# Pair extraction moved to Vector-engine block transposes and packed copies, with a four-bank Gram rotation and a rescheduled tile pipeline

A Trainium2 kernel in raw Bass, reviewed for correctness before it was run.

## The reference

~~~python
import numpy as np
import jax
import jax.numpy as jnp
def _softmax(x, axis=-1):
    return jax.nn.softmax(x, axis=axis)
def _gelu(x):
    return jax.nn.gelu(x, approximate=True)
def _silu(x):
    return jax.nn.silu(x)
def _sigmoid(x):
    return jax.nn.sigmoid(x)
def _layernorm(x, axis=-1, eps=1e-05):
    m = jnp.mean(x, axis=axis, keepdims=True)
    v = jnp.var(x, axis=axis, keepdims=True)
    return (x - m) / jnp.sqrt(v + eps)
def _scatter_add(tgt, idx, src, axis=0):
    return tgt.at[idx].add(src)
def _segment_sum(src, seg, n):
    return jax.ops.segment_sum(src, seg, n)
kernel_name = 'mk_dlrm_tower_d1_rec_r8_99ea77'
def setup_inputs(seed: int=0):
    np.random.seed(seed)
    _w = jnp.asarray
    def _rec_inputs():
        import jax
        import jax.numpy as jnp
        _tk = jax.random.key(seed)
        ids = jnp.stack([jax.random.randint(jax.random.fold_in(_tk, 200 + f), (512,), 0, v, jnp.int32) for f, v in enumerate([1250, 12500, 1000, 1000, 1000, 1250, 12500, 125000, 12500, 1000, 1000, 1250, 12500, 12500, 1250, 1250, 1250, 1000, 1000, 1250, 1000, 12500, 1000, 1250, 1250, 1250])], axis=1)
        tbl_0 = 0.05 * jax.random.normal(jax.random.fold_in(_tk, 500 + 0), (1250, 128), jnp.float32)
        tbl_1 = 0.05 * jax.random.normal(jax.random.fold_in(_tk, 500 + 1), (12500, 128), jnp.float32)
        tbl_2 = 0.05 * jax.random.normal(jax.random.fold_in(_tk, 500 + 2), (1000, 128), jnp.float32)
        tbl_3 = 0.05 * jax.random.normal(jax.random.fold_in(_tk, 500 + 3), (1000, 128), jnp.float32)
        tbl_4 = 0.05 * jax.random.normal(jax.random.fold_in(_tk, 500 + 4), (1000, 128), jnp.float32)
        tbl_5 = 0.05 * jax.random.normal(jax.random.fold_in(_tk, 500 + 5), (1250, 128), jnp.float32)
        tbl_6 = 0.05 * jax.random.normal(jax.random.fold_in(_tk, 500 + 6), (12500, 128), jnp.float32)
        tbl_7 = 0.05 * jax.random.normal(jax.random.fold_in(_tk, 500 + 7), (125000, 128), jnp.float32)
        tbl_8 = 0.05 * jax.random.normal(jax.random.fold_in(_tk, 500 + 8), (12500, 128), jnp.float32)
        tbl_9 = 0.05 * jax.random.normal(jax.random.fold_in(_tk, 500 + 9), (1000, 128), jnp.float32)
        tbl_10 = 0.05 * jax.random.normal(jax.random.fold_in(_tk, 500 + 10), (1000, 128), jnp.float32)
        tbl_11 = 0.05 * jax.random.normal(jax.random.fold_in(_tk, 500 + 11), (1250, 128), jnp.float32)
        tbl_12 = 0.05 * jax.random.normal(jax.random.fold_in(_tk, 500 + 12), (12500, 128), jnp.float32)
        tbl_13 = 0.05 * jax.random.normal(jax.random.fold_in(_tk, 500 + 13), (12500, 128), jnp.float32)
        tbl_14 = 0.05 * jax.random.normal(jax.random.fold_in(_tk, 500 + 14), (1250, 128), jnp.float32)
        tbl_15 = 0.05 * jax.random.normal(jax.random.fold_in(_tk, 500 + 15), (1250, 128), jnp.float32)
        tbl_16 = 0.05 * jax.random.normal(jax.random.fold_in(_tk, 500 + 16), (1250, 128), jnp.float32)
        tbl_17 = 0.05 * jax.random.normal(jax.random.fold_in(_tk, 500 + 17), (1000, 128), jnp.float32)
        tbl_18 = 0.05 * jax.random.normal(jax.random.fold_in(_tk, 500 + 18), (1000, 128), jnp.float32)
        tbl_19 = 0.05 * jax.random.normal(jax.random.fold_in(_tk, 500 + 19), (1250, 128), jnp.float32)
        tbl_20 = 0.05 * jax.random.normal(jax.random.fold_in(_tk, 500 + 20), (1000, 128), jnp.float32)
        tbl_21 = 0.05 * jax.random.normal(jax.random.fold_in(_tk, 500 + 21), (12500, 128), jnp.float32)
        tbl_22 = 0.05 * jax.random.normal(jax.random.fold_in(_tk, 500 + 22), (1000, 128), jnp.float32)
        tbl_23 = 0.05 * jax.random.normal(jax.random.fold_in(_tk, 500 + 23), (1250, 128), jnp.float32)
        tbl_24 = 0.05 * jax.random.normal(jax.random.fold_in(_tk, 500 + 24), (1250, 128), jnp.float32)
        tbl_25 = 0.05 * jax.random.normal(jax.random.fold_in(_tk, 500 + 25), (1250, 128), jnp.float32)
        _rk = jax.random.fold_in(_tk, 7)
        r_dense_features = -0.000520686 + 1.00062 * jax.random.normal(jax.random.fold_in(_rk, 101), (512, 128), jnp.float32)
        W_top1 = 0.0405887 * jax.random.normal(jax.random.fold_in(_tk, 801), (607, 512), jnp.float32)
        W_top2 = 0.0441942 * jax.random.normal(jax.random.fold_in(_tk, 802), (512, 256), jnp.float32)
        W_top3 = 0.0625 * jax.random.normal(jax.random.fold_in(_tk, 803), (256, 1), jnp.float32)
        b_top1 = jnp.zeros((512,), jnp.float32)
        b_top2 = jnp.zeros((256,), jnp.float32)
        return (r_dense_features, ids, tbl_0, tbl_1, tbl_2, tbl_3, tbl_4, tbl_5, tbl_6, tbl_7, tbl_8, tbl_9, tbl_10, tbl_11, tbl_12, tbl_13, tbl_14, tbl_15, tbl_16, tbl_17, tbl_18, tbl_19, tbl_20, tbl_21, tbl_22, tbl_23, tbl_24, tbl_25, W_top1, b_top1, W_top2, b_top2, W_top3)
    r_dense_features, ids, tbl_0, tbl_1, tbl_2, tbl_3, tbl_4, tbl_5, tbl_6, tbl_7, tbl_8, tbl_9, tbl_10, tbl_11, tbl_12, tbl_13, tbl_14, tbl_15, tbl_16, tbl_17, tbl_18, tbl_19, tbl_20, tbl_21, tbl_22, tbl_23, tbl_24, tbl_25, W_top1, b_top1, W_top2, b_top2, W_top3 = _rec_inputs()
    def _L0_rec_setup():
        import jax, jax.numpy as jnp
        import numpy as np
        NUM_SPARSE = 26
        EMBED_DIM = 128
        BATCH = 2048
        key = jax.random.key(seed)
        k1, k2 = jax.random.split(key)
        dense_features = jax.random.normal(k1, (BATCH, EMBED_DIM), dtype=jnp.float32)
        sparse_features = jax.random.normal(k2, (BATCH, NUM_SPARSE, EMBED_DIM), dtype=jnp.float32)
        return {'dense_features': dense_features, 'sparse_features': sparse_features}
    _L0_rec_all = _L0_rec_setup()
    _L0_rec_in = {k: v for k, v in _L0_rec_all.items() if k in ()}
    del _L0_rec_all
    return {'r_dense_features': r_dense_features, 'ids': ids, 'tbl_0': tbl_0, 'tbl_1': tbl_1, 'tbl_2': tbl_2, 'tbl_3': tbl_3, 'tbl_4': tbl_4, 'tbl_5': tbl_5, 'tbl_6': tbl_6, 'tbl_7': tbl_7, 'tbl_8': tbl_8, 'tbl_9': tbl_9, 'tbl_10': tbl_10, 'tbl_11': tbl_11, 'tbl_12': tbl_12, 'tbl_13': tbl_13, 'tbl_14': tbl_14, 'tbl_15': tbl_15, 'tbl_16': tbl_16, 'tbl_17': tbl_17, 'tbl_18': tbl_18, 'tbl_19': tbl_19, 'tbl_20': tbl_20, 'tbl_21': tbl_21, 'tbl_22': tbl_22, 'tbl_23': tbl_23, 'tbl_24': tbl_24, 'tbl_25': tbl_25, 'W_top1': W_top1, 'b_top1': b_top1, 'W_top2': W_top2, 'b_top2': b_top2, 'W_top3': W_top3}
def reference(r_dense_features, ids, tbl_0, tbl_1, tbl_2, tbl_3, tbl_4, tbl_5, tbl_6, tbl_7, tbl_8, tbl_9, tbl_10, tbl_11, tbl_12, tbl_13, tbl_14, tbl_15, tbl_16, tbl_17, tbl_18, tbl_19, tbl_20, tbl_21, tbl_22, tbl_23, tbl_24, tbl_25, W_top1, b_top1, W_top2, b_top2, W_top3):
    import jax
    import jax.numpy as jnp
    def _L0_rec_ref(dense_features, sparse_features):
        import jax, jax.numpy as jnp
        import numpy as np
        NUM_SPARSE = 26
        EMBED_DIM = 128
        BATCH = 2048
        F = NUM_SPARSE + 1
        combined = jnp.concatenate([dense_features[:, None, :], sparse_features], axis=1)
        interactions = jnp.einsum('bfd,bgd->bfg', combined, combined)
        iu, ju = jnp.triu_indices(F, k=1)
        interactions_flat = interactions[:, iu, ju]
        return jnp.concatenate([dense_features, interactions_flat], axis=1)
    e = jnp.stack([tbl_0[ids[:, 0]], tbl_1[ids[:, 1]], tbl_2[ids[:, 2]], tbl_3[ids[:, 3]], tbl_4[ids[:, 4]], tbl_5[ids[:, 5]], tbl_6[ids[:, 6]], tbl_7[ids[:, 7]], tbl_8[ids[:, 8]], tbl_9[ids[:, 9]], tbl_10[ids[:, 10]], tbl_11[ids[:, 11]], tbl_12[ids[:, 12]], tbl_13[ids[:, 13]], tbl_14[ids[:, 14]], tbl_15[ids[:, 15]], tbl_16[ids[:, 16]], tbl_17[ids[:, 17]], tbl_18[ids[:, 18]], tbl_19[ids[:, 19]], tbl_20[ids[:, 20]], tbl_21[ids[:, 21]], tbl_22[ids[:, 22]], tbl_23[ids[:, 23]], tbl_24[ids[:, 24]], tbl_25[ids[:, 25]]], axis=1)
    z = _L0_rec_ref(r_dense_features, e)
    z = z.reshape(z.shape[0], -1)
    h = jnp.concatenate([z, r_dense_features], axis=1)
    h = jnp.maximum(h @ W_top1 + b_top1, 0.0)
    h = jnp.maximum(h @ W_top2 + b_top2, 0.0)
    y = h @ W_top3
    return y
_drawn_inputs = setup_inputs
def setup_inputs(seed=0):
    import zlib
    import numpy as np
    out = dict(_drawn_inputs(seed))
    spreads = {'b_top1': (0.0, 0.1), 'b_top2': (0.0, 0.1)}
    factors = {}
    for name, (base, spread) in spreads.items():
        noise = np.random.default_rng([zlib.crc32(name.encode()), seed]).standard_normal(out[name].shape)
        drawn = base * np.exp(spread * noise) if base else spread * noise
        out[name] = jnp.asarray(drawn.astype(out[name].dtype))
    for name, factor in factors.items():
        out[name] = (out[name] * factor).astype(out[name].dtype)
    return out
~~~

## The kernel before

This version passed the check below.

~~~python
import concourse.bass as bass
from concourse import mybir
from contextlib import ExitStack
P = 128
B, D = 512, 128
TABLES = 26
F = TABLES + 1
TILES = B // P
S, Q = 4, 32
BLOCK = 32
PER_DMA = P // BLOCK
BLOCKS = B // BLOCK
R = P // BLOCK
E = Q // R
ONEHOT = [2, 3, 4, 9, 10, 17]
NOH = len(ONEHOT)
OH_ROWS, OH_CHUNKS = 1000, 8
OH_K = OH_ROWS // OH_CHUNKS
GATHERED = [t for t in range(TABLES) if t not in ONEHOT]
NGA = len(GATHERED)
SLOTS = [t + 1 for t in ONEHOT] + [0] + [t + 1 for t in GATHERED]
DENSE_SLOT = NOH
DMAS = NGA // PER_DMA
GATHER_SLOT = DENSE_SLOT + 1
PARTS = [(0, 2), (2, DMAS)]
ROW_BUFS = R
FP = 32
G1 = F - 1
PAIRS = F * (F - 1) // 2
PAIR_CHUNKS = 3
PC = PAIRS // PAIR_CHUNKS
H1, H2 = 512, 256
M1, M2 = H1 // P, H2 // P
QB = 4
GB = Q // QB
RAW_BUFS, PART_BUFS, OH_BUFS = 3, 2, 8
ACT_CHUNK = OH_CHUNKS - 1
HALF = OH_CHUNKS // 2
def pair_at(g):
    return g * (g - 1) // 2
def tower(nc, ids_gather, table_start, ids_oh, dense, tables, gather_tables, w1_dense, w1_pairs, b1, w2, b2, w3, y):
    f32, f32r, i32 = mybir.dt.float32, mybir.dt.float32r, mybir.dt.int32
    ALU, ACT = mybir.AluOpType, mybir.ActivationFunctionType
    with ExitStack() as ctx:
        def sb(name, shape, dt=f32):
            return ctx.enter_context(nc.sbuf_tensor(name, shape, dt))
        def sem(name):
            return ctx.enter_context(nc.semaphore(name))
        ids_sb = sb("ids_sb", [P, BLOCKS, DMAS], i32)
        start_sb = sb("start_sb", [P, DMAS], i32)
        index = sb("index", [P, BLOCKS * DMAS], i32)
        ids_rep = sb("ids_rep", [P, NOH, B], i32)
        dense_sb = sb("dense_sb", [P, TILES, D])
        rows = sb("rows", [P, ROW_BUFS, DMAS, D])
        feat = sb("feat", [P, TILES, Q, S, FP])
        ident = sb("ident", [P, P])
        row_no_i = sb("row_no_i", [P, OH_CHUNKS], i32)
        row_no = sb("row_no", [P, OH_CHUNKS])
        minus_row_no = sb("minus_row_no", [P, 1])
        distance = sb("distance", [P, B])
        raw = sb("raw", [P, RAW_BUFS, OH_CHUNKS, D])
        hi = sb("hi", [P, PART_BUFS, OH_CHUNKS, D], f32r)
        lo = sb("lo", [P, PART_BUFS, OH_CHUNKS, D], f32r)
        onehot = sb("onehot", [P, OH_BUFS, B], f32r)
        gram = sb("gram", [P, Q, S, G1])
        pairs = sb("pairs", [Q, S, PAIRS])
        pairsT = sb("pairsT", [PC, PAIR_CHUNKS, P])
        wd = sb("wd", [P, 2, H1])
        wds = sb("wds", [P, H1])
        wp = sb("wp", [PC, PAIR_CHUNKS, H1])
        w2_sb = sb("w2_sb", [P, M1, H2])
        w3_sb = sb("w3_sb", [P, M2])
        b1_sb = sb("b1_sb", [P, M1])
        b2_sb = sb("b2_sb", [P, M2])
        h1 = sb("h1", [P, M1, P])
        h2 = sb("h2", [P, M2, P])
        y_sb = sb("y_sb", [1, B])
        ps = [ctx.enter_context(nc.psum_tensor(f"ps{i}", [P, 512], f32)) for i in range(8)]
        ps_feat = ps[0:2]
        ps_gram = ps[2:4]
        ps_pair = ps[4:6]
        ps_zt = ps[6]
        ps_mlp = ps[7]
        ids_landed, ids_oh_landed = sem("ids_landed"), [sem(f"ids_oh_landed{i}") for i in range(NOH)]
        dense_landed, w1_landed, w23_landed = sem("dense_landed"), sem("w1_landed"), sem("w23_landed")
        raw_landed = [sem(f"raw_landed{i}") for i in range(RAW_BUFS)]
        rows_landed = [[sem(f"rows_landed{h}_{j}") for j in range(len(PARTS))] for h in range(ROW_BUFS)]
        index_ready, dense_done, dense_out = sem("index_ready"), sem("dense_done"), sem("dense_out")
        distance_ready, onehot_ready_a = sem("distance_ready"), sem("onehot_ready_a")
        ident_ready, row_no_made, row_no_ready, pad_ready = (sem("ident_ready"), sem("row_no_made"),
                                                             sem("row_no_ready"), sem("pad_ready"))
        hi_ready, lo_ready, onehot_ready, onehot_used, lookup_out = (
            sem("hi_ready"), sem("lo_ready"), sem("onehot_ready"), sem("onehot_used"), sem("lookup_out"))
        feat_done, feat_out = sem("feat_done"), sem("feat_out")
        gram_done, gram_out_v, gram_out_a = sem("gram_done"), sem("gram_out_v"), sem("gram_out_a")
        pair_done, pair_out_v, pair_out_a = sem("pair_done"), sem("pair_out_v"), sem("pair_out_a")
        zt_done, zt_out, wds_ready = sem("zt_done"), sem("zt_out"), sem("wds_ready")
        h1a_done, h1b_done, h1a_out, h1b_out = sem("h1a_done"), sem("h1b_done"), sem("h1a_out"), sem("h1b_out")
        h2a_done, h2b_done, h2a_out, h2b_out = sem("h2a_done"), sem("h2b_done"), sem("h2a_out"), sem("h2b_out")
        y_done, y_out, y_stored = sem("y_done"), sem("y_out"), sem("y_stored")
        block = ctx.enter_context(nc.Block())
        @block.gpsimd
        def _(pool):
            pool.iota(row_no_i[:, :], pattern=[[1, OH_CHUNKS]], base=0,
                      channel_multiplier=OH_CHUNKS).then_inc(row_no_made, 1)
            pool.memset(ident[:, :], 0.0).then_inc(ident_ready, 1)
            pool.wait_ge(ident_ready, 1)
            pool.affine_select(out=ident[:, :], in_=ident[:, :], compare_op=ALU.not_equal, fill=1.0, base=0,
                               pattern=[[-1, P]], channel_multiplier=1).then_inc(ident_ready, 1)
            pool.wait_ge(index_ready, 1)
            def gather_tile(t):
                for slot in range(R):
                    if t:
                        pool.wait_ge(feat_done, (t - 1) * R * len(PARTS) + (slot + 1) * len(PARTS))
                    for j, (a, b) in enumerate(PARTS):
                        for m in range(a, b):
                            pool.indirect_dma_start(
                                out=rows[:, slot, m, :], out_offset=None, in_=gather_tables,
                                in_offset=bass.IndirectOffsetOnAxis(
                                    ap=index[:, (t * R + slot) * DMAS + m:(t * R + slot) * DMAS + m + 1], axis=0),
                            ).then_inc(rows_landed[slot][j], 16)
            for t in range(TILES):
                gather_tile(t)
        @block.sync
        def _(sp):
            sp.dma_start(ids_sb[:, :, :], ids_gather).then_inc(ids_landed, 16)
            sp.dma_start(start_sb[:, :], table_start).then_inc(ids_landed, 16)
            def load_ids(i):
                sp.dma_start(ids_rep[:, i, :], ids_oh[i, :].partition_broadcast(P)).then_inc(ids_oh_landed[i], 16)
            def load_table(i):
                src = tables[ONEHOT[i]].rearrange("(p c) d -> p c d", c=OH_CHUNKS)
                for a, b in ((0, 112), (112, OH_K)):
                    sp.dma_start(raw[a:b, i % RAW_BUFS], src[a:b]).then_inc(raw_landed[i % RAW_BUFS], 16)
            load_ids(0)
            load_table(0)
            load_ids(1)
            load_table(1)
            sp.dma_start(dense_sb[:, :, :], dense.rearrange("(t p) d -> p t d", p=P)).then_inc(dense_landed, 16)
            load_ids(2)
            load_table(2)
            for i in range(RAW_BUFS, NOH):
                load_ids(i)
            for i in range(RAW_BUFS, NOH):
                sp.wait_ge(lo_ready, 2 * (i - RAW_BUFS + 1))
                load_table(i)
            sp.dma_start(wd[:, :, :], w1_dense.rearrange("(k p) n -> p k n", p=P)).then_inc(w1_landed, 16)
            sp.dma_start(wp[:, :, :], w1_pairs.rearrange("(k p) n -> p k n", p=PC)).then_inc(w1_landed, 16)
            sp.dma_start(b1_sb[:, :], b1).then_inc(w1_landed, 16)
            sp.dma_start(w2_sb[:, :, :], w2.rearrange("(k p) n -> p k n", p=P)).then_inc(w23_landed, 16)
            sp.dma_start(w3_sb[:, :], w3).then_inc(w23_landed, 16)
            sp.dma_start(b2_sb[:, :], b2).then_inc(w23_landed, 16)
            sp.wait_ge(y_out, TILES)
            sp.dma_start(y.rearrange("b o -> o b"), y_sb[:, :]).then_inc(y_stored, 16)
            sp.wait_ge(y_stored, 16)
        @block.scalar
        def _(act):
            def high_part(i):
                act.wait_ge(raw_landed[i % RAW_BUFS], 32 * (i // RAW_BUFS + 1))
                if i >= PART_BUFS:
                    act.wait_ge(onehot_used, OH_CHUNKS * (i - PART_BUFS + 1))
                for c in (0, HALF):
                    nc.scalar.activation(hi[0:OH_K, i % PART_BUFS, c:c + HALF], raw[0:OH_K, i % RAW_BUFS, c:c + HALF],
                                         ACT.Copy).then_inc(hi_ready, 1)
            def lookup_evacuate(i):
                act.wait_ge(onehot_used, OH_CHUNKS * (i + 1))
                nc.scalar.activation(
                    feat[:, :, :, :, i].rearrange("d t (r e) s -> d (t r) s e", e=E),
                    ps_pair[i % 2][:, :].rearrange("d (k s e) -> d k s e", s=S, e=E), ACT.Copy).then_inc(lookup_out, 1)
            def dense_evacuate():
                act.wait_ge(dense_done, 1)
                nc.scalar.activation(
                    feat[:, :, :, :, DENSE_SLOT].rearrange("d t (r e) s -> d (t r) s e", e=E),
                    ps_zt[:, :].rearrange("d (k s e) -> d k s e", s=S, e=E), ACT.Copy).then_inc(dense_out, 1)
            def one_hot(i):
                n = i * OH_CHUNKS + ACT_CHUNK
                if i == 0:
                    act.wait_ge(row_no_ready, 2)
                act.wait_ge(ids_oh_landed[i], 16)
                if n >= OH_BUFS:
                    act.wait_ge(onehot_used, n - OH_BUFS + 1)
                nc.scalar.activation(distance[0:OH_K, :], ids_rep[0:OH_K, i], ACT.Abs,
                                     bias=minus_row_no[0:OH_K, :]).then_inc(distance_ready, 1)
                act.wait_ge(distance_ready, i + 1)
                nc.scalar.activation(onehot[0:OH_K, n % OH_BUFS], distance[0:OH_K, :], ACT.Relu, bias=1.0,
                                     scale=-1.0).then_inc(onehot_ready_a, 1)
            def feat_evacuate(k):
                t, r = divmod(k, R)
                for j, (a, b) in enumerate(PARTS):
                    act.wait_ge(feat_done, k * len(PARTS) + j + 1)
                    first = GATHER_SLOT + a * PER_DMA
                    nc.scalar.activation(
                        feat[:, t, r * E:(r + 1) * E, :, first:first + (b - a) * PER_DMA].rearrange("d e s f -> d f s e"),
                        ps_feat[j][:, 0:(b - a) * P].rearrange("d (f s e) -> d f s e", s=S, e=E),
                        ACT.Copy).then_inc(feat_out, 1)
            def gram_evacuate(t, k):
                act.wait_ge(gram_done, t * GB + k + 1)
                nc.scalar.activation(gram[:, k * QB:(k + 1) * QB].rearrange("p q s g -> p (q s g)"),
                                     ps_gram[1][:, 0:QB * S * G1], ACT.Copy).then_inc(gram_out_a, 1)
            def pair_evacuate(t, s):
                act.wait_ge(pair_done, t * S + s + 1)
                nc.scalar.activation(pairs[:, s, :], ps_pair[1][0:Q, 0:PAIRS], ACT.Copy).then_inc(pair_out_a, 1)
            def h1_first_half(t):
                act.wait_ge(h1a_done, t + 1)
                if t == 0:
                    act.wait_ge(w1_landed, 48)
                for m in range(M1 // 2):
                    last = nc.scalar.activation(h1[:, m, :], ps_mlp[:, m * P:(m + 1) * P], ACT.Relu,
                                                bias=b1_sb[:, m:m + 1])
                last.then_inc(h1a_out, 1)
            def h2_first_half(t):
                act.wait_ge(h2a_done, t + 1)
                if t == 0:
                    act.wait_ge(w23_landed, 48)
                nc.scalar.activation(h2[:, 0, :], ps_mlp[:, 0:P], ACT.Relu, bias=b2_sb[:, 0:1]).then_inc(h2a_out, 1)
            high_part(0)
            dense_evacuate()
            one_hot(0)
            high_part(1)
            for i in range(NOH):
                if i + 1 < NOH:
                    one_hot(i + 1)
                lookup_evacuate(i)
                if i + 2 < NOH:
                    high_part(i + 2)
                if i:
                    feat_evacuate(i - 1)
            for t in range(TILES):
                for r in range(R):
                    if t and r < 2:
                        feat_evacuate(t * R + r + 1)
                    if t and r == 2:
                        h1_first_half(t - 1)
                    if t and r == 3:
                        h2_first_half(t - 1)
                    gram_evacuate(t, 2 * r + 1)
                    if t and r == 2:
                        feat_evacuate(t * R + 3)
                if t and t + 1 < TILES:
                    feat_evacuate((t + 1) * R)
                for s in range(1, S, 2):
                    pair_evacuate(t, s)
            h1_first_half(TILES - 1)
            h2_first_half(TILES - 1)
        @block.vector
        def _(dve):
            def low_part(i, half):
                dve.wait_ge(hi_ready, 2 * i + half + 1)
                if i >= PART_BUFS:
                    dve.wait_ge(onehot_used, OH_CHUNKS * (i - PART_BUFS + 1))
                c = half * HALF
                nc.vector.tensor_tensor(lo[0:OH_K, i % PART_BUFS, c:c + HALF], raw[0:OH_K, i % RAW_BUFS, c:c + HALF],
                                        hi[0:OH_K, i % PART_BUFS, c:c + HALF].bitcast(f32),
                                        ALU.subtract).then_inc(lo_ready, 1)
            def one_hots(i, half):
                if half == 0:
                    dve.wait_ge(ids_oh_landed[i], 16)
                for c in range(half * HALF, (half + 1) * HALF):
                    if c == ACT_CHUNK:
                        continue
                    n = i * OH_CHUNKS + c
                    if n >= OH_BUFS:
                        dve.wait_ge(onehot_used, n - OH_BUFS + 1)
                    nc.vector.tensor_scalar(onehot[0:OH_K, n % OH_BUFS], ids_rep[0:OH_K, i],
                                            row_no[0:OH_K, c:c + 1], None, ALU.is_equal).then_inc(onehot_ready, 1)
            def gram_evacuate(t, k):
                dve.wait_ge(gram_done, t * GB + k + 1)
                nc.vector.tensor_copy(gram[:, k * QB:(k + 1) * QB].rearrange("p q s g -> p (q s g)"),
                                      ps_gram[0][:, 0:QB * S * G1]).then_inc(gram_out_v, 1)
            def pair_evacuate(t, s):
                dve.wait_ge(pair_done, t * S + s + 1)
                nc.vector.tensor_copy(pairs[:, s, :], ps_pair[0][0:Q, 0:PAIRS]).then_inc(pair_out_v, 1)
            def zt_evacuate(t):
                dve.wait_ge(zt_done, t + 1)
                nc.vector.tensor_copy(pairsT[:, :, :], ps_zt[0:PC, 0:PAIR_CHUNKS * P]
                                      .rearrange("p (c b) -> p c b", b=P)).then_inc(zt_out, 1)
            def h1_second_half(t):
                dve.wait_ge(h1b_done, t + 1)
                for m in range(M1 // 2, M1):
                    k = m - M1 // 2
                    last = nc.vector.tensor_scalar(h1[:, m, :], ps_zt[:, k * P:(k + 1) * P], b1_sb[:, m:m + 1], 0.0,
                                                   ALU.add, ALU.max)
                last.then_inc(h1b_out, 1)
            def h2_second_half(t):
                dve.wait_ge(h2b_done, t + 1)
                if t == 0:
                    dve.wait_ge(w23_landed, 48)
                nc.vector.tensor_scalar(h2[:, 1, :], ps_zt[:, 0:P], b2_sb[:, 1:2], 0.0,
                                        ALU.add, ALU.max).then_inc(h2b_out, 1)
            def y_evacuate(t):
                dve.wait_ge(y_done, t + 1)
                nc.vector.tensor_copy(y_sb[0:1, t * P:(t + 1) * P].rearrange("o (r s e) -> o s r e", r=R, s=S),
                                      ps_mlp[0:1, 0:P].rearrange("o (s r e) -> o s r e", s=S, r=R)).then_inc(y_out, 1)
            dve.wait_ge(row_no_made, 1)
            nc.vector.tensor_copy(row_no[:, :], row_no_i[:, :]).then_inc(row_no_ready, 1)
            dve.wait_ge(row_no_ready, 1)
            nc.vector.tensor_scalar(minus_row_no[:, :], row_no[:, ACT_CHUNK:ACT_CHUNK + 1], -1.0, None,
                                    ALU.mult).then_inc(row_no_ready, 1)
            dve.wait_ge(ids_landed, 32)
            nc.vector.tensor_tensor(index[:, :].rearrange("p (k m) -> p k m", m=DMAS), ids_sb[:, :, :],
                                    start_sb[:, :].unsqueeze(1).to_broadcast([P, BLOCKS, DMAS]),
                                    ALU.add).then_inc(index_ready, 1)
            for i in range(NOH):
                if i == 1:
                    nc.vector.memset(feat[:, :, :, :, F:FP].rearrange("d t q s f -> d (t q s) f"),
                                     0.0).then_inc(pad_ready, 1)
                for half in range(2):
                    one_hots(i, half)
                    low_part(i, half)
            dve.wait_ge(w1_landed, 48)
            nc.vector.tensor_tensor(wds[:, :], wd[:, 0, :], wd[:, 1, :], ALU.add).then_inc(wds_ready, 1)
            for t in range(TILES):
                for r in range(R):
                    if t and r == 2:
                        h1_second_half(t - 1)
                    if t and r == 3:
                        h2_second_half(t - 1)
                    gram_evacuate(t, 2 * r)
                if t:
                    y_evacuate(t - 1)
                for s in range(0, S, 2):
                    pair_evacuate(t, s)
                zt_evacuate(t)
            h1_second_half(TILES - 1)
            h2_second_half(TILES - 1)
            y_evacuate(TILES - 1)
        @block.tensor
        def _(pe):
            def lookup(i):
                if i >= 2:
                    pe.wait_ge(lookup_out, i - 1)
                for c in range(OH_CHUNKS):
                    if c % HALF == 0:
                        pe.wait_ge(hi_ready, 2 * i + c // HALF + 1)
                        pe.wait_ge(lo_ready, 2 * i + c // HALF + 1)
                    n = i * OH_CHUNKS + c
                    if c == ACT_CHUNK:
                        pe.wait_ge(onehot_ready_a, i + 1)
                    else:
                        pe.wait_ge(onehot_ready, i * (OH_CHUNKS - 1) + c + 1)
                    nc.tensor.matmul(ps_pair[i % 2][:, :], hi[0:OH_K, i % PART_BUFS, c], onehot[0:OH_K, n % OH_BUFS],
                                     start=(c == 0), stop=False)
                    last = nc.tensor.matmul(ps_pair[i % 2][:, :], lo[0:OH_K, i % PART_BUFS, c],
                                            onehot[0:OH_K, n % OH_BUFS], start=False, stop=(c == OH_CHUNKS - 1))
                    last.then_inc(onehot_used, 1)
            def dense_transpose():
                pe.wait_ge(dense_landed, 16)
                for t in range(TILES):
                    last = nc.tensor.transpose(ps_zt[:, t * P:(t + 1) * P], dense_sb[:, t, :], ident[:, :])
                last.then_inc(dense_done, 1)
            def feat_transpose(k):
                slot, use = k % ROW_BUFS, k // ROW_BUFS
                for j, (a, b) in enumerate(PARTS):
                    if k:
                        pe.wait_ge(feat_out, (k - 1) * len(PARTS) + j + 1)
                    pe.wait_ge(rows_landed[slot][j], 16 * (b - a) * (use + 1))
                    for m in range(a, b):
                        last = nc.tensor.transpose(ps_feat[j][:, (m - a) * P:(m - a + 1) * P], rows[:, slot, m, :],
                                                   ident[:, :])
                    last.then_inc(feat_done, 1)
            def gram_bank(t, k):
                n = t * GB + k
                if n >= 2:
                    pe.wait_ge((gram_out_v, gram_out_a)[n % 2], n // 2)
                for i in range(QB):
                    q = k * QB + i
                    last = nc.tensor.matmul(ps_gram[n % 2][:, i * S * G1:(i + 1) * S * G1],
                                            feat[:, t, q].rearrange("d s f -> d (s f)"), feat[:, t, q, :, 1:F],
                                            start=True, stop=True)
                last.then_inc(gram_done, 1)
            def pair_transpose(t, s):
                n = t * S + s
                if n >= 2:
                    pe.wait_ge((pair_out_v, pair_out_a)[n % 2], n // 2)
                for g in range(1, F):
                    last = nc.tensor.transpose(ps_pair[n % 2][0:Q, pair_at(g):pair_at(g) + g],
                                               gram[Q * s:Q * s + g, :, s, g - 1],
                                               ident[Q * s:Q * s + g, Q * s:Q * s + g])
                last.then_inc(pair_done, 1)
            def zt_transpose(t):
                pe.wait_ge(pair_out_v, 2 * (t + 1))
                pe.wait_ge(pair_out_a, 2 * (t + 1))
                if t:
                    pe.wait_ge(h2b_out, t)
                for s in range(S):
                    for c in range(PAIR_CHUNKS):
                        last = nc.tensor.transpose(ps_zt[0:PC, c * P + s * Q:c * P + (s + 1) * Q],
                                                   pairs[:, s, c * PC:(c + 1) * PC], ident[0:Q, 0:Q])
                last.then_inc(zt_done, 1)
            def layer1(t):
                if t == 0:
                    pe.wait_ge(wds_ready, 1)
                    pe.wait_ge(w1_landed, 48)
                pe.wait_ge(zt_out, t + 1)
                if t:
                    pe.wait_ge(y_out, t)
                dense_t = feat[:, t, :, :, DENSE_SLOT].rearrange("d q s -> d s q")
                for m in range(M1):
                    half, k = divmod(m, M1 // 2)
                    out = (ps_mlp, ps_zt)[half][:, k * P:(k + 1) * P]
                    nc.tensor.matmul(out, wds[:, m * P:(m + 1) * P], dense_t, start=True, stop=False)
                    for c in range(PAIR_CHUNKS):
                        last = nc.tensor.matmul(out, wp[:, c, m * P:(m + 1) * P], pairsT[:, c, :],
                                                start=False, stop=(c == PAIR_CHUNKS - 1))
                    if k == M1 // 2 - 1:
                        last.then_inc((h1a_done, h1b_done)[half], 1)
            def layer2(t):
                if t == 0:
                    pe.wait_ge(w23_landed, 48)
                pe.wait_ge(h1a_out, t + 1)
                for m in range(M2):
                    for c in range(M1):
                        if m == 0 and c == M1 // 2:
                            pe.wait_ge(h1b_out, t + 1)
                        last = nc.tensor.matmul((ps_mlp, ps_zt)[m][:, 0:P], w2_sb[:, c, m * P:(m + 1) * P], h1[:, c, :],
                                                start=(c == 0), stop=(c == M1 - 1))
                    last.then_inc((h2a_done, h2b_done)[m], 1)
            def layer3(t):
                pe.wait_ge(h2a_out, t + 1)
                pe.wait_ge(h2b_out, t + 1)
                for c in range(M2):
                    last = nc.tensor.matmul(ps_mlp[0:1, 0:P], w3_sb[:, c:c + 1], h2[:, c, :],
                                            start=(c == 0), stop=(c == M2 - 1))
                last.then_inc(y_done, 1)
            pe.wait_ge(ident_ready, 2)
            dense_transpose()
            for i in range(NOH):
                lookup(i)
                if i:
                    feat_transpose(i - 1)
            pe.wait_ge(pad_ready, 1)
            pe.wait_ge(dense_out, 1)
            pe.wait_ge(lookup_out, NOH)
            for t in range(TILES):
                for r in range(R):
                    if t and r < 2:
                        feat_transpose(t * R + r + 1)
                    if t and r == 2:
                        layer1(t - 1)
                    if t and r == 3:
                        layer2(t - 1)
                    pe.wait_ge(feat_out, (t * R + r + 1) * len(PARTS))
                    gram_bank(t, 2 * r)
                    gram_bank(t, 2 * r + 1)
                    if t and r == 2:
                        feat_transpose(t * R + 3)
                if t:
                    layer3(t - 1)
                if t and t + 1 < TILES:
                    feat_transpose((t + 1) * R)
                pe.wait_ge(gram_out_v, (t + 1) * GB // 2)
                pe.wait_ge(gram_out_a, (t + 1) * GB // 2)
                for s in range(S):
                    pair_transpose(t, s)
                zt_transpose(t)
            layer1(TILES - 1)
            layer2(TILES - 1)
            layer3(TILES - 1)
def kernel(**inputs):
    import numpy as _np
    import concourse.bacc as _bacc
    from concourse import mybir as _mybir
    from concourse.bass_utils import run_bass_kernel_spmd as _run
    nc = _bacc.Bacc("TRN2", target_bir_lowering=False, num_devices=1)
    ids = _np.asarray(inputs["ids"])
    w1 = _np.asarray(inputs["W_top1"])
    reference_pair = {}
    for f in range(F):
        for g in range(f + 1, F):
            reference_pair[f, g] = len(reference_pair)
    order = [D + reference_pair[min(SLOTS[f], SLOTS[g]), max(SLOTS[f], SLOTS[g])] for g in range(1, F) for f in range(g)]
    gathered = ids[:, GATHERED]
    starts = _np.cumsum([0] + [inputs[f"tbl_{i}"].shape[0] for i in GATHERED[:-1]]).astype(_np.int32)
    laid = {
        "ids_gather": gathered.reshape(BLOCKS, BLOCK, DMAS, PER_DMA).transpose(3, 1, 0, 2).reshape(P, BLOCKS, DMAS),
        "table_start": _np.repeat(starts.reshape(DMAS, PER_DMA).T, BLOCK, axis=0),
        "gather_tables": _np.concatenate([_np.asarray(inputs[f"tbl_{i}"]) for i in GATHERED], axis=0),
        "ids_oh": ids[:, ONEHOT].T,
        "dense": inputs["r_dense_features"],
        **{f"tbl_{i}": inputs[f"tbl_{i}"] for i in ONEHOT},
        "w1_dense": _np.concatenate([w1[0:D], w1[D + PAIRS:]], axis=0),
        "w1_pairs": w1[order],
        "b1": _np.asarray(inputs["b_top1"]).reshape(M1, P).T,
        "w2": inputs["W_top2"],
        "b2": _np.asarray(inputs["b_top2"]).reshape(M2, P).T,
        "w3": _np.asarray(inputs["W_top3"]).reshape(M2, P).T,
    }
    arrays, args = {}, {}
    for name, a in laid.items():
        a = _np.ascontiguousarray(a)
        arrays[f"in_{name}"] = a
        args[name] = nc.dram_tensor(f"in_{name}", a.shape, _mybir.dt.from_np(a.dtype), kind="ExternalInput").ap()
    args["tables"] = {i: args.pop(f"tbl_{i}") for i in ONEHOT}
    out = nc.dram_tensor("y", (B, 1), _mybir.dt.float32, kind="ExternalOutput").ap()
    tower(nc, y=out, **args)
    r = _run(nc, [arrays], core_ids=[0])
    return r.results[0]["y"]
~~~

## The change

The change replaces the 104 small TensorE transposes per tile that extracted the pair products. The Vector engine turns each 32×32 Gram block into `turned`, ScalarE and the Vector engine pack rectangles and diagonals of it into `packed`, and three full 128-row TensorE transposes then produce the layer-1 operand. `ORDER` defines the new pair order and also permutes the rows of `W_top1` on the host. Gram results now rotate over four PSUM banks with a double-buffered `gram`, so the pair work and MLP of tile t-1 overlap the Gram of tile t, and the first loads and dense work are reordered to start the lookups earlier.

~~~diff
--- before.py
+++ after.py
@@ -35,10 +35,22 @@
 GB = Q // QB
 RAW_BUFS, PART_BUFS, OH_BUFS = 3, 2, 8
 ACT_CHUNK = OH_CHUNKS - 1
 HALF = OH_CHUNKS // 2
-def pair_at(g):
-    return g * (g - 1) // 2
+PACK = 5
+STARTS = range(1, F - 1, PACK)
+def rectangle(a):
+    return [(f, g) for g in range(a, min(a + PACK, F)) for f in range(a)]
+def diagonal(n):
+    return [(a + i, a + i + n) for a in STARTS for i in range(PACK - n)]
+PACKED = {}
+ORDER = []
+for part, members in ([(("rectangle", a), rectangle(a)) for a in (*STARTS, F - 1)]
+                      + [(("diagonal", n), diagonal(n)) for n in range(1, PACK)]):
+    PACKED[part] = len(ORDER)
+    ORDER += members
+assert len(ORDER) == len(set(ORDER)) == PAIRS
+LATE = 14
 def tower(nc, ids_gather, table_start, ids_oh, dense, tables, gather_tables, w1_dense, w1_pairs, b1, w2, b2, w3, y):
     f32, f32r, i32 = mybir.dt.float32, mybir.dt.float32r, mybir.dt.int32
     ALU, ACT = mybir.AluOpType, mybir.ActivationFunctionType
     with ExitStack() as ctx:
@@ -61,10 +73,11 @@
         raw = sb("raw", [P, RAW_BUFS, OH_CHUNKS, D])
         hi = sb("hi", [P, PART_BUFS, OH_CHUNKS, D], f32r)
         lo = sb("lo", [P, PART_BUFS, OH_CHUNKS, D], f32r)
         onehot = sb("onehot", [P, OH_BUFS, B], f32r)
-        gram = sb("gram", [P, Q, S, G1])
-        pairs = sb("pairs", [Q, S, PAIRS])
+        gram = sb("gram", [P, 2, Q, S, G1])
+        turned = sb("turned", [P, G1, Q])
+        packed = sb("packed", [P, PAIRS])
         pairsT = sb("pairsT", [PC, PAIR_CHUNKS, P])
         wd = sb("wd", [P, 2, H1])
         wds = sb("wds", [P, H1])
         wp = sb("wp", [PC, PAIR_CHUNKS, H1])
@@ -76,10 +89,10 @@
         h2 = sb("h2", [P, M2, P])
         y_sb = sb("y_sb", [1, B])
         ps = [ctx.enter_context(nc.psum_tensor(f"ps{i}", [P, 512], f32)) for i in range(8)]
         ps_feat = ps[0:2]
-        ps_gram = ps[2:4]
-        ps_pair = ps[4:6]
+        ps_gram = ps[2:6]
+        ps_lookup = ps[4:6]
         ps_zt = ps[6]
         ps_mlp = ps[7]
         ids_landed, ids_oh_landed = sem("ids_landed"), [sem(f"ids_oh_landed{i}") for i in range(NOH)]
         dense_landed, w1_landed, w23_landed = sem("dense_landed"), sem("w1_landed"), sem("w23_landed")
@@ -92,9 +105,9 @@
         hi_ready, lo_ready, onehot_ready, onehot_used, lookup_out = (
             sem("hi_ready"), sem("lo_ready"), sem("onehot_ready"), sem("onehot_used"), sem("lookup_out"))
         feat_done, feat_out = sem("feat_done"), sem("feat_out")
         gram_done, gram_out_v, gram_out_a = sem("gram_done"), sem("gram_out_v"), sem("gram_out_a")
-        pair_done, pair_out_v, pair_out_a = sem("pair_done"), sem("pair_out_v"), sem("pair_out_a")
+        turned_ready, packed_v, packed_a = sem("turned_ready"), sem("packed_v"), sem("packed_a")
         zt_done, zt_out, wds_ready = sem("zt_done"), sem("zt_out"), sem("wds_ready")
         h1a_done, h1b_done, h1a_out, h1b_out = sem("h1a_done"), sem("h1b_done"), sem("h1a_out"), sem("h1b_out")
         h2a_done, h2b_done, h2a_out, h2b_out = sem("h2a_done"), sem("h2b_done"), sem("h2a_out"), sem("h2b_out")
         y_done, y_out, y_stored = sem("y_done"), sem("y_out"), sem("y_stored")
@@ -122,18 +135,16 @@
             for t in range(TILES):
                 gather_tile(t)
         @block.sync
         def _(sp):
-            sp.dma_start(ids_sb[:, :, :], ids_gather).then_inc(ids_landed, 16)
-            sp.dma_start(start_sb[:, :], table_start).then_inc(ids_landed, 16)
             def load_ids(i):
                 sp.dma_start(ids_rep[:, i, :], ids_oh[i, :].partition_broadcast(P)).then_inc(ids_oh_landed[i], 16)
             def load_table(i):
                 src = tables[ONEHOT[i]].rearrange("(p c) d -> p c d", c=OH_CHUNKS)
                 for a, b in ((0, 112), (112, OH_K)):
                     sp.dma_start(raw[a:b, i % RAW_BUFS], src[a:b]).then_inc(raw_landed[i % RAW_BUFS], 16)
+            load_table(0)
             load_ids(0)
-            load_table(0)
             load_ids(1)
             load_table(1)
             sp.dma_start(dense_sb[:, :, :], dense.rearrange("(t p) d -> p t d", p=P)).then_inc(dense_landed, 16)
             load_ids(2)
@@ -153,8 +164,10 @@
             sp.dma_start(y.rearrange("b o -> o b"), y_sb[:, :]).then_inc(y_stored, 16)
             sp.wait_ge(y_stored, 16)
         @block.scalar
         def _(act):
+            act.dma_start(ids_sb[:, :, :], ids_gather).then_inc(ids_landed, 16)
+            act.dma_start(start_sb[:, :], table_start).then_inc(ids_landed, 16)
             def high_part(i):
                 act.wait_ge(raw_landed[i % RAW_BUFS], 32 * (i // RAW_BUFS + 1))
                 if i >= PART_BUFS:
                     act.wait_ge(onehot_used, OH_CHUNKS * (i - PART_BUFS + 1))
@@ -164,9 +177,9 @@
             def lookup_evacuate(i):
                 act.wait_ge(onehot_used, OH_CHUNKS * (i + 1))
                 nc.scalar.activation(
                     feat[:, :, :, :, i].rearrange("d t (r e) s -> d (t r) s e", e=E),
-                    ps_pair[i % 2][:, :].rearrange("d (k s e) -> d k s e", s=S, e=E), ACT.Copy).then_inc(lookup_out, 1)
+                    ps_lookup[i % 2][:, :].rearrange("d (k s e) -> d k s e", s=S, e=E), ACT.Copy).then_inc(lookup_out, 1)
             def dense_evacuate():
                 act.wait_ge(dense_done, 1)
                 nc.scalar.activation(
                     feat[:, :, :, :, DENSE_SLOT].rearrange("d t (r e) s -> d (t r) s e", e=E),
@@ -193,13 +206,27 @@
                         ps_feat[j][:, 0:(b - a) * P].rearrange("d (f s e) -> d f s e", s=S, e=E),
                         ACT.Copy).then_inc(feat_out, 1)
             def gram_evacuate(t, k):
                 act.wait_ge(gram_done, t * GB + k + 1)
-                nc.scalar.activation(gram[:, k * QB:(k + 1) * QB].rearrange("p q s g -> p (q s g)"),
-                                     ps_gram[1][:, 0:QB * S * G1], ACT.Copy).then_inc(gram_out_a, 1)
-            def pair_evacuate(t, s):
-                act.wait_ge(pair_done, t * S + s + 1)
-                nc.scalar.activation(pairs[:, s, :], ps_pair[1][0:Q, 0:PAIRS], ACT.Copy).then_inc(pair_out_a, 1)
+                if t >= 2:
+                    act.wait_ge(turned_ready, 2 * (t - 1))
+                nc.scalar.activation(gram[:, t % 2, k * QB:(k + 1) * QB].rearrange("p q s g -> p (q s g)"),
+                                     ps_gram[k % 4][:, 0:QB * S * G1], ACT.Copy).then_inc(gram_out_a, 1)
+            def pack(t, starts, last):
+                for a in starts:
+                    n = min(PACK, F - a)
+                    at = PACKED["rectangle", a]
+                    step = nc.scalar.activation(packed[:, at:at + n * a].rearrange("p (g f) -> p g f", f=a),
+                                                turned[:, a - 1:a - 1 + n, 0:a], ACT.Copy)
+                if last:
+                    step.then_inc(packed_a, 1)
+            def pack_tile(t):
+                act.wait_ge(turned_ready, 2 * t + 1)
+                if t:
+                    act.wait_ge(zt_done, t)
+                pack(t, [a for a in (*STARTS, F - 1) if a >= LATE], False)
+                act.wait_ge(turned_ready, 2 * t + 2)
+                pack(t, [a for a in STARTS if a < LATE], True)
             def h1_first_half(t):
                 act.wait_ge(h1a_done, t + 1)
                 if t == 0:
                     act.wait_ge(w1_landed, 48)
@@ -212,34 +239,35 @@
                 if t == 0:
                     act.wait_ge(w23_landed, 48)
                 nc.scalar.activation(h2[:, 0, :], ps_mlp[:, 0:P], ACT.Relu, bias=b2_sb[:, 0:1]).then_inc(h2a_out, 1)
             high_part(0)
-            dense_evacuate()
-            one_hot(0)
             high_part(1)
             for i in range(NOH):
-                if i + 1 < NOH:
-                    one_hot(i + 1)
+                one_hot(i)
                 lookup_evacuate(i)
                 if i + 2 < NOH:
                     high_part(i + 2)
-                if i:
+                if i == 0:
+                    dense_evacuate()
+                else:
                     feat_evacuate(i - 1)
             for t in range(TILES):
-                for r in range(R):
-                    if t and r < 2:
-                        feat_evacuate(t * R + r + 1)
-                    if t and r == 2:
-                        h1_first_half(t - 1)
-                    if t and r == 3:
-                        h2_first_half(t - 1)
-                    gram_evacuate(t, 2 * r + 1)
-                    if t and r == 2:
-                        feat_evacuate(t * R + 3)
-                if t and t + 1 < TILES:
-                    feat_evacuate((t + 1) * R)
-                for s in range(1, S, 2):
-                    pair_evacuate(t, s)
+                if t:
+                    feat_evacuate(t * R + 1)
+                gram_evacuate(t, 0)
+                gram_evacuate(t, 1)
+                if t:
+                    pack_tile(t - 1)
+                    feat_evacuate(t * R + 2)
+                gram_evacuate(t, 2)
+                gram_evacuate(t, 3)
+                if t:
+                    h1_first_half(t - 1)
+                    feat_evacuate(t * R + 3)
+                    h2_first_half(t - 1)
+                    if t + 1 < TILES:
+                        feat_evacuate((t + 1) * R)
+            pack_tile(TILES - 1)
             h1_first_half(TILES - 1)
             h2_first_half(TILES - 1)
         @block.vector
         def _(dve):
@@ -263,13 +291,32 @@
                     nc.vector.tensor_scalar(onehot[0:OH_K, n % OH_BUFS], ids_rep[0:OH_K, i],
                                             row_no[0:OH_K, c:c + 1], None, ALU.is_equal).then_inc(onehot_ready, 1)
             def gram_evacuate(t, k):
                 dve.wait_ge(gram_done, t * GB + k + 1)
-                nc.vector.tensor_copy(gram[:, k * QB:(k + 1) * QB].rearrange("p q s g -> p (q s g)"),
-                                      ps_gram[0][:, 0:QB * S * G1]).then_inc(gram_out_v, 1)
-            def pair_evacuate(t, s):
-                dve.wait_ge(pair_done, t * S + s + 1)
-                nc.vector.tensor_copy(pairs[:, s, :], ps_pair[0][0:Q, 0:PAIRS]).then_inc(pair_out_v, 1)
+                nc.vector.tensor_copy(gram[:, t % 2, k * QB:(k + 1) * QB].rearrange("p q s g -> p (q s g)"),
+                                      ps_gram[k % 4][:, 0:QB * S * G1]).then_inc(gram_out_v, 1)
+            def turn(t):
+                dve.wait_ge(gram_out_v, (t + 1) * GB // 2)
+                dve.wait_ge(gram_out_a, (t + 1) * GB // 2)
+                if t:
+                    dve.wait_ge(packed_a, t)
+                    dve.wait_ge(packed_v, t)
+                for a, b in ((LATE, F), (1, LATE)):
+                    for s in range(S):
+                        last = nc.vector.transpose(
+                            turned[s * Q:(s + 1) * Q, a - 1:b - 1, :],
+                            gram[s * Q:(s + 1) * Q, t % 2, :, s, a - 1:b - 1].rearrange("p q g -> p g q"))
+                    last.then_inc(turned_ready, 1)
+            def pack_diagonals(t):
+                dve.wait_ge(turned_ready, 2 * t + 2)
+                if t:
+                    dve.wait_ge(zt_done, t)
+                for n in range(1, PACK):
+                    at, k = PACKED["diagonal", n], PACK - n
+                    last = nc.vector.tensor_copy(
+                        packed[:, at:at + k * len(STARTS)].rearrange("p (k i) -> p k i", i=k),
+                        bass.AP(tensor=turned, offset=(n * Q + 1), ap=[[G1 * Q, P], [PACK * Q + PACK, len(STARTS)], [Q + 1, k]]))
+                last.then_inc(packed_v, 1)
             def zt_evacuate(t):
                 dve.wait_ge(zt_done, t + 1)
                 nc.vector.tensor_copy(pairsT[:, :, :], ps_zt[0:PC, 0:PAIR_CHUNKS * P]
                                       .rearrange("p (c b) -> p c b", b=P)).then_inc(zt_out, 1)
@@ -308,19 +355,25 @@
                     low_part(i, half)
             dve.wait_ge(w1_landed, 48)
             nc.vector.tensor_tensor(wds[:, :], wd[:, 0, :], wd[:, 1, :], ALU.add).then_inc(wds_ready, 1)
             for t in range(TILES):
-                for r in range(R):
-                    if t and r == 2:
-                        h1_second_half(t - 1)
-                    if t and r == 3:
-                        h2_second_half(t - 1)
-                    gram_evacuate(t, 2 * r)
-                if t:
-                    y_evacuate(t - 1)
-                for s in range(0, S, 2):
-                    pair_evacuate(t, s)
-                zt_evacuate(t)
+                if t:
+                    turn(t - 1)
+                    if t >= 2:
+                        y_evacuate(t - 2)
+                    pack_diagonals(t - 1)
+                    zt_evacuate(t - 1)
+                gram_evacuate(t, 4)
+                gram_evacuate(t, 5)
+                if t:
+                    h1_second_half(t - 1)
+                    h2_second_half(t - 1)
+                gram_evacuate(t, 6)
+                gram_evacuate(t, 7)
+            turn(TILES - 1)
+            y_evacuate(TILES - 2)
+            pack_diagonals(TILES - 1)
+            zt_evacuate(TILES - 1)
             h1_second_half(TILES - 1)
             h2_second_half(TILES - 1)
             y_evacuate(TILES - 1)
         @block.tensor
@@ -336,11 +389,11 @@
                     if c == ACT_CHUNK:
                         pe.wait_ge(onehot_ready_a, i + 1)
                     else:
                         pe.wait_ge(onehot_ready, i * (OH_CHUNKS - 1) + c + 1)
-                    nc.tensor.matmul(ps_pair[i % 2][:, :], hi[0:OH_K, i % PART_BUFS, c], onehot[0:OH_K, n % OH_BUFS],
+                    nc.tensor.matmul(ps_lookup[i % 2][:, :], hi[0:OH_K, i % PART_BUFS, c], onehot[0:OH_K, n % OH_BUFS],
                                      start=(c == 0), stop=False)
-                    last = nc.tensor.matmul(ps_pair[i % 2][:, :], lo[0:OH_K, i % PART_BUFS, c],
+                    last = nc.tensor.matmul(ps_lookup[i % 2][:, :], lo[0:OH_K, i % PART_BUFS, c],
                                             onehot[0:OH_K, n % OH_BUFS], start=False, stop=(c == OH_CHUNKS - 1))
                     last.then_inc(onehot_used, 1)
             def dense_transpose():
                 pe.wait_ge(dense_landed, 16)
@@ -357,35 +410,27 @@
                         last = nc.tensor.transpose(ps_feat[j][:, (m - a) * P:(m - a + 1) * P], rows[:, slot, m, :],
                                                    ident[:, :])
                     last.then_inc(feat_done, 1)
             def gram_bank(t, k):
-                n = t * GB + k
-                if n >= 2:
-                    pe.wait_ge((gram_out_v, gram_out_a)[n % 2], n // 2)
+                half = GB // 2
+                if k >= half:
+                    pe.wait_ge(gram_out_a, t * half + k - half + 1)
+                elif t:
+                    pe.wait_ge(gram_out_v, (t - 1) * half + k + 1)
                 for i in range(QB):
                     q = k * QB + i
-                    last = nc.tensor.matmul(ps_gram[n % 2][:, i * S * G1:(i + 1) * S * G1],
+                    last = nc.tensor.matmul(ps_gram[k % 4][:, i * S * G1:(i + 1) * S * G1],
                                             feat[:, t, q].rearrange("d s f -> d (s f)"), feat[:, t, q, :, 1:F],
                                             start=True, stop=True)
                 last.then_inc(gram_done, 1)
-            def pair_transpose(t, s):
-                n = t * S + s
-                if n >= 2:
-                    pe.wait_ge((pair_out_v, pair_out_a)[n % 2], n // 2)
-                for g in range(1, F):
-                    last = nc.tensor.transpose(ps_pair[n % 2][0:Q, pair_at(g):pair_at(g) + g],
-                                               gram[Q * s:Q * s + g, :, s, g - 1],
-                                               ident[Q * s:Q * s + g, Q * s:Q * s + g])
-                last.then_inc(pair_done, 1)
             def zt_transpose(t):
-                pe.wait_ge(pair_out_v, 2 * (t + 1))
-                pe.wait_ge(pair_out_a, 2 * (t + 1))
+                pe.wait_ge(packed_v, t + 1)
+                pe.wait_ge(packed_a, t + 1)
                 if t:
                     pe.wait_ge(h2b_out, t)
-                for s in range(S):
-                    for c in range(PAIR_CHUNKS):
-                        last = nc.tensor.transpose(ps_zt[0:PC, c * P + s * Q:c * P + (s + 1) * Q],
-                                                   pairs[:, s, c * PC:(c + 1) * PC], ident[0:Q, 0:Q])
+                for c in range(PAIR_CHUNKS):
+                    last = nc.tensor.transpose(ps_zt[0:PC, c * P:(c + 1) * P], packed[:, c * PC:(c + 1) * PC],
+                                               ident[:, :])
                 last.then_inc(zt_done, 1)
             def layer1(t):
                 if t == 0:
                     pe.wait_ge(wds_ready, 1)
@@ -421,38 +466,42 @@
                     last = nc.tensor.matmul(ps_mlp[0:1, 0:P], w3_sb[:, c:c + 1], h2[:, c, :],
                                             start=(c == 0), stop=(c == M2 - 1))
                 last.then_inc(y_done, 1)
             pe.wait_ge(ident_ready, 2)
-            dense_transpose()
             for i in range(NOH):
                 lookup(i)
-                if i:
+                if i == 0:
+                    dense_transpose()
+                else:
                     feat_transpose(i - 1)
             pe.wait_ge(pad_ready, 1)
             pe.wait_ge(dense_out, 1)
             pe.wait_ge(lookup_out, NOH)
+            def gram_block(t, r):
+                pe.wait_ge(feat_out, (t * R + r + 1) * len(PARTS))
+                gram_bank(t, 2 * r)
+                gram_bank(t, 2 * r + 1)
             for t in range(TILES):
-                for r in range(R):
-                    if t and r < 2:
-                        feat_transpose(t * R + r + 1)
-                    if t and r == 2:
-                        layer1(t - 1)
-                    if t and r == 3:
-                        layer2(t - 1)
-                    pe.wait_ge(feat_out, (t * R + r + 1) * len(PARTS))
-                    gram_bank(t, 2 * r)
-                    gram_bank(t, 2 * r + 1)
-                    if t and r == 2:
-                        feat_transpose(t * R + 3)
-                if t:
-                    layer3(t - 1)
+                if t:
+                    feat_transpose(t * R + 1)
+                gram_block(t, 0)
+                if t >= 2:
+                    layer3(t - 2)
+                if t:
+                    feat_transpose(t * R + 2)
+                gram_block(t, 1)
+                if t:
+                    zt_transpose(t - 1)
+                gram_block(t, 2)
+                if t:
+                    layer1(t - 1)
+                    feat_transpose(t * R + 3)
+                    layer2(t - 1)
+                gram_block(t, 3)
                 if t and t + 1 < TILES:
                     feat_transpose((t + 1) * R)
-                pe.wait_ge(gram_out_v, (t + 1) * GB // 2)
-                pe.wait_ge(gram_out_a, (t + 1) * GB // 2)
-                for s in range(S):
-                    pair_transpose(t, s)
-                zt_transpose(t)
+            layer3(TILES - 2)
+            zt_transpose(TILES - 1)
             layer1(TILES - 1)
             layer2(TILES - 1)
             layer3(TILES - 1)
 def kernel(**inputs):
@@ -466,9 +515,9 @@
     reference_pair = {}
     for f in range(F):
         for g in range(f + 1, F):
             reference_pair[f, g] = len(reference_pair)
-    order = [D + reference_pair[min(SLOTS[f], SLOTS[g]), max(SLOTS[f], SLOTS[g])] for g in range(1, F) for f in range(g)]
+    order = [D + reference_pair[min(SLOTS[f], SLOTS[g]), max(SLOTS[f], SLOTS[g])] for f, g in ORDER]
     gathered = ids[:, GATHERED]
     starts = _np.cumsum([0] + [inputs[f"tbl_{i}"].shape[0] for i in GATHERED[:-1]]).astype(_np.int32)
     laid = {
         "ids_gather": gathered.reshape(BLOCKS, BLOCK, DMAS, PER_DMA).transpose(3, 1, 0, 2).reshape(P, BLOCKS, DMAS),
~~~

## The check

The check is the build for the chip, then a run in the instruction-level simulator with its race detector on. The run must end, and the outputs must be finite and agree with the reference within bounds. The ways it can end:

A. it passes
B. a data race: two accesses to the same memory (SBUF, PSUM or DRAM) that nothing orders, a PSUM bank conflict among them
C. a semaphore race: a wait that different increments can meet, or an increment or clear that is not ordered with a wait and can change what the wait sees
D. deadlock or hang: instructions wait on each other for ever, whether the build finds the cycle, the simulator stops, or the run times out
E. NaN or inf turns up in an output or on the way
F. wrong values: finite, but they differ from the reference by more than the check allows
G. a read of memory that was never written or still holds another tile's data, or an access out of bounds
H. the build refuses the kernel: no space, an operand or instruction that the hardware rules do not allow, or a check of the builder such as low-precision accumulation
I. the chip stops the program with an error

## The review, before the run

**Pair order and layout.** The rectangles hold 5+30+55+80+105+26 = 301 pairs and the diagonals 20+15+10+5 = 50, which makes 351; the assert also excludes duplicates. `turn` maps `gram[s*32+f, half, q, s, g-1]` to `turned[s*32+q, g-1, f]`, one 32×32 block per g. The rectangle copies run g outer and f inner, as `rectangle` does.

The hand-built AP reads `n*32+1 + j*165 + i*33`. With a = 1+5j this equals `(a+i+n-1)*32 + (a+i)`, the pair (a+i, a+i+n). Its largest offset is 792 of a row of 832, and its partition step `G1*Q` is exactly one row, as the Trainium skill's SBUF page requires. `w1[order]` iterates the same `ORDER`. Columns of `ps_zt` are still `s*32+q`, matching `dense_t` and `y_evacuate`.

**`turned`.** DVE writes g 14..26, increments, then writes g 1..13 and increments. After `2*t+1`, ACT reads only a = 16, 21, 26, which is indices 15..25; DVE may still be writing 0..12. The a = 11 rectangle straddles LATE (g 11..15), but it runs after `2*t+2`. Reuse waits on `packed_a >= t` and `packed_v >= t`.

**`packed`.** ACT owns columns 0..300 and DVE owns 301..350. PE waits for both semaphores at t+1, and both writers wait on `zt_done >= t` before reuse.

**`gram` halves.** ACT overwrites half t%2 after `turned_ready >= 2*(t-1)`, the exact count after `turn(t-2)`. DVE's own reuse is ordered by its wait in `pack_diagonals(t-2)`. `turn` waits for four evacuations per engine per tile, its own included. Pad rows 27..31 are zero through `pad_ready`, so the transpose reads no unwritten bytes.

**PSUM.** Bank k%4 alternates between ACT (k<4) and DVE (k≥4).
- k≥4 waits `gram_out_a >= 4t+k-3`, which means (t,k-4) is out.
- k<4 waits `gram_out_v >= 4(t-1)+k+1`, which means (t-1,k+4) is out.
- Banks 4 and 5 are shared with `ps_lookup`, but `lookup_out >= NOH` comes before the first Gram.
- `ps_zt`: dense is ordered by `dense_out`; `zt_transpose(t)` waits `h2b_out >= t`, `layer1` waits `zt_out`, and `layer2` waits `h1b_out`.
- `ps_mlp`: `layer3` waits `h2a_out`; the next `layer1` waits `y_out`.

**`pairsT`, `h1`, `h2`.** PE runs layer1(t-1) before zt(t), layer2(t-1) before layer1(t), and layer3(t-1) before layer2(t). The done increments therefore cover the readers.

**Deadlock, trip by trip.** At t=1 PE runs feat 5, bank pair 0, feat 6, pair 1, zt(0), pair 2, layer1(0), feat 7, layer2(0), pair 3, feat 8. ACT runs feat 5, gram 0 and 1, pack(0), feat 6, gram 2 and 3, h1, feat 7, h2, feat 8. DVE runs turn, diagonals, zt, gram 4 and 5, h1, h2, gram 6 and 7. Every wait points to earlier work. From t=2, `layer3(t-2)` needs only work from tile t-1, and `y_evacuate(t-2)` follows it. The tail covers layer3 and y for tiles 2 and 3, so `y_out` reaches 4.

**Prologue.** `one_hot(i)` now precedes `lookup_evacuate(i)`. PE's `lookup(i+1)` needs `one_hot(i+1)`, which waits behind `feat_evacuate(i-1)`; PE issues that transpose before `lookup(i+1)`. `distance` reuse is ordered through `onehot_used >= 8i`. The id loads move to ACT's queue, and both are still covered by `ids_landed >= 32`.

**Space and numerics.** SBUF comes to about 193,000 bytes per partition, below the usable 208 KiB. The new moves are fp32 copies, so precision does not change.

**Least trusted.** `nc.vector.transpose` takes a 3-D fp32 operand of 13 blocks with q strided by 104. The skill's Vector-engine page describes independent in-place 32×32 blocks; both APs are [32, 13, 32], and each run of 32 is one block. A builder restriction on dtype or rank is the remaining doubt, followed by the raw `bass.AP`.

A 87%, B 3%, C 1%, D 2%, E 0.5%, F 2.5%, G 1%, H 2.5%, I 0.5%

Forecast: A

## The result

The version passed the check.

## Why

The run ended, raised no race and agreed with the reference. No variant with a wait removed is shown, so each "slip" below is read from the code and not run.

**Pair order.** The six rectangles hold 5+30+55+80+105+26 = 301 columns and the four diagonals 20+15+10+5 = 50, which makes 351. The device and the host both use `ORDER`: `PACKED` gives the device columns, and `for f, g in ORDER` gives the rows of `w1_pairs`. With the old comprehension left on the host, every weight would still be finite, but many would multiply the wrong product.

**Diagonal access pattern.** The offset `n * Q + 1` with steps `PACK * Q + PACK` = 165 and `Q + 1` = 33 lands on index (g-1)*32 + f for f = 1+5j+i and g = f+n. The largest is 33 + 4*165 + 3*33 = 792, inside a row of `G1*Q` = 832. A step of `PACK * Q` would move g on and leave f behind, which gives wrong values.

**Early reads of `turned`.** The first increment covers g 14..26. After `act.wait_ge(turned_ready, 2 * t + 1)`, ScalarE reads only the rectangles at 16, 21 and 26, which are indices 15..25. The rectangle at 11 covers g 11..15 and crosses `LATE`; `if a < LATE` puts it after `2 * t + 2`. Choosing the early rectangles by their last g instead would let ScalarE read indices 10..12 while the Vector engine may still be writing them.

**Reuse of `turned` and `packed`.** `turn` waits for `packed_a` and `packed_v` at `t`, so both packers of the tile before are done. Both packers wait `zt_done >= t`, so TensorE has read the old `packed`. TensorE in turn waits for both packers at `t + 1`. The six ScalarE copies and the four diagonal copies each signal only on the last one. That relies on in-order completion within an engine, as `h1_first_half` and `h1_second_half` already did in the version that passed before.

**Gram banks.** Bank `k % 4` serves k and k+4. For k ≥ 4, `gram_out_a >= 4t+k-3` means that the ScalarE copy of (t, k-4) is done. For k < 4, `gram_out_v >= 4(t-1)+k+1` means that the Vector copy of (t-1, k+4) is done. A threshold one lower would let TensorE write a bank that is still being read, at tile 0 for k ≥ 4 and at tile 1 for k < 4; in some later trips another wait also covers the copy.

**Gram halves.** For t ≥ 2, ScalarE waits `turned_ready >= 2*(t-1)`. Tiles 0 to t-2 make exactly that many increments, so `turn(t-2)` has finished with that half. The Vector engine's own writes come after its wait in `pack_diagonals(t-2)`.

**No cycle.** In a later tile, TensorE's `zt_transpose(t-1)` comes after Gram banks 0 to 3. Those wait for Vector copies of tile t-1 and for feature copies that ScalarE makes before `pack_tile(t-1)`; ScalarE also copies k = 0 and 1 before it. The Vector engine does `turn`, the diagonals and `zt_evacuate` before its copy of k = 4. The tail makes the last two `y_evacuate` calls, so `y_out` reaches 4.

**Not settled.** The pass shows that the order is sufficient for this check, not that each wait is necessary. Nothing shown measures whether the new schedule is faster.

## On a chip

The Trainium skill's VectorE page describes the Vector transpose as independent 32×32 blocks and times it in bf16. It does not state how an fp32 operand of 13 strided blocks behaves, so the values of `turned` on a chip, like the speed of the new schedule, remain not run.

## The review in hindsight

The forecast of A was right. What decided it was working the overlaps with numbers: the rectangle at 11 was seen to cross `LATE` and was placed after `2*t+2`, the diagonal access pattern was reduced to (g-1)*32+f, and each bank wait was turned into the exact copy that it covers.

The review has two real weaknesses. "ACT owns columns 0..300 and DVE owns 301..350. PE waits for both semaphores at t+1" leaves out that only the last copy of each group increments. The argument needs in-order completion on the engine, which the earlier version's `last.then_inc(h1a_out, 1)` already relied on.

Also, "independent in-place 32×32 blocks" is loose. The transpose goes from `gram` to `turned`, and the block order of a 3-D fp32 operand was inferred from the shapes. The review did name that operand as its least trusted place, and agreement with the reference settles it for the simulator only.

## What to carry to other kernels

When a producer signals part of a buffer early, list the index range of every consumer that runs on the early signal, and look for one that straddles the split. When banks rotate between two consumers, turn each wait threshold into the single copy it proves done, for the first and the last trip. When data is packed in a new order, derive the device offsets and the host's permutation from one list, and check the total, the absence of duplicates, that each hand-written source offset names the listed pair, and the largest offset.
